# A change to a kernel

A Trainium2 kernel in raw Bass. Each change is traced through the code before it is run; then its result is given, and at the end why.

## The inputs

From the reference program:

~~~python
kernel_name = 'mk_gnn_preln_d4_gnn_r32_5a5eee'
~~~

The reference program's inputs, by name, type and shape:

~~~text
x: float32 [50000, 128]
src: int32 [50000]
dst: int32 [50000]
edge_weight: float32 [50000]
L0_gnn_W1: float32 [128, 128]
L0_gnn_b1: float32 [128]
L0_gnn_W2: float32 [128, 128]
L0_gnn_b2: float32 [128]
L1_gnn_W: float32 [128, 256]
L1_gnn_b: float32 [128]
L2_gnn_W_self1: float32 [128, 256]
L2_gnn_W_neigh1: float32 [128, 256]
L2_gnn_b1: float32 [256]
L2_gnn_W_self2: float32 [256, 128]
L2_gnn_W_neigh2: float32 [256, 128]
L2_gnn_b2: float32 [128]
L3_gnn_We1: float32 [257, 128]
L3_gnn_be1: float32 [128]
L3_gnn_We2: float32 [128, 128]
L3_gnn_be2: float32 [128]
L3_gnn_Wu1: float32 [256, 128]
L3_gnn_bu1: float32 [128]
L3_gnn_Wu2: float32 [128, 128]
L3_gnn_bu2: float32 [128]
L3_gnn_gamma: float32 [128]
L3_gnn_beta: float32 [128]
~~~

## The kernel

This version passes the check below. Parts that the changes do not touch are left out, as marked.

~~~python
from contextlib import ExitStack
import concourse.bass as bass
from concourse import mybir
F32 = mybir.dt.float32
F16 = mybir.dt.float16
BF16 = mybir.dt.bfloat16
I32 = mybir.dt.int32
ALU = mybir.AluOpType
ACT = mybir.ActivationFunctionType
ds = bass.ds
P = 128
NODES = 50000
EDGES = 50000
BLOCKS = 392
TILES = 392
NP = BLOCKS * P
PAD_NODE = NP - 1
STEPS = TILES + BLOCKS
US = 8
STEPW = 2 * US
WINS = STEPS // US
CH = 4
CHUNKS = TILES // CH
NLOADS = 24
TABW = [512, STEPS - 512, TILES]
Q4 = 4
BC = BLOCKS // Q4
GROUPS = BLOCKS // Q4
TURNS = GROUPS // 2
RING = 32
GC = 4
AGR = 52
W4 = Q4 * P
FULL = NODES // W4
STRIPES = GROUPS - 1
REST = (NODES - FULL * W4) // Q4
EPS = 1e-5
LEADE = 5
assert STEPS % US == 0 and WINS == GROUPS and TILES == GC * GROUPS and FULL == GROUPS - 1 and NODES % Q4 == 0
class Chain:
    def __init__(self, eng, sem):
        self.eng, self.sem, self.done, self.i, self.k, self.per = eng, sem, 0, None, 0, 0
    def turn(self, i, per, first=0):
        self.i, self.k, self.per, self.first = i, 0, per, first
    def over(self, n):
        assert self.k == 2 * self.per, (self.k, self.per)
        self.done += (n - self.first) * self.per
        self.i = None
    def mark(self, ins):
        ins.then_inc(self.sem, 1)
        if self.i is None:
            self.done += 1
            return self.done
        self.k += 1
        return self.i, self.per, self.done - self.first * self.per + self.k
    def made(self, less):
        if self.i is None:
            return self.done - less
        return self.i, self.per, self.done - self.first * self.per + self.k - less
    def after(self, mark):
        if not isinstance(mark, int):
            mark = mark[0] * mark[1] + mark[2]
        self.eng.wait_ge(self.sem, mark)
    def link(self, ins):
        self.after(self.mark(ins))
class Parity:
    odd = 0
    @staticmethod
    def of(i):
        return i % 2 if isinstance(i, int) else Parity.odd
def staggered(eng, parts, chain=None, links=0):
    parts = [part if len(part) == 3 else (*part, part[0]) for part in parts]
    ends = sorted((g + depth, k, g) for k, (lag, _, depth) in enumerate(parts) for g in range(GROUPS - lag, GROUPS))
    most = max(lag for lag, _, _ in parts)
    first = max(1, (most + 3) // 2)
    first += (TURNS - first) % 2
    assert first % 2 == 1
    for n in range(2 * first):
        for lag, do, _ in parts:
            if n >= lag:
                do(*divmod(n - lag, 2))
    with eng.Fori(first, TURNS - 1, 2) as i:
        if chain:
            chain.turn(i, 2 * links, first)
        for b in range(4):
            for lag, do, _ in parts:
                back, parity = divmod(b - lag, 2)
                Parity.odd = (1 + back) % 2
                do(i + back, parity)
        if chain:
            chain.over(TURNS)
    for _, k, g in ends:
        parts[k][1](*divmod(g, 2))
def program(nc, a, out):
    with ExitStack() as ctx, ExitStack() as early:
        def sb(name, shape, dt=F32):
            return ctx.enter_context(nc.sbuf_tensor(name, shape, dt))
        def tmp(name, shape, dt=F32):
            return early.enter_context(nc.sbuf_tensor(name, shape, dt))
        def sem(name):
            return ctx.enter_context(nc.semaphore(name))
        def pair(name):
            return [sem(f"{name}{k}") for k in range(2)]
        def dram(name, shape, dt=F32):
            return nc.dram_tensor(name, shape, dt).ap()
# ... lines 106 to 108 left out
        states = {d: dram(f"state{d}", [GROUPS, P, W4]) for d in (1, 2, 3, 4, 5)}
        own_d = dram("own_products", [GROUPS, P, 2 * W4])
        h5_d = dram("h5_turned", [GROUPS, P, W4])
        e_d = dram("messages", [(TILES + US) * P, P])
# ... lines 113 to 115 left out
        def rows(t, g):
            return t[0:(t.shape[0] // W4) * W4, :].rearrange("(g p j) d -> g p (j d)", j=Q4, p=P)[g]
        def striped(t, r):
            return t[0:STRIPES * W4, :].rearrange("(p s j) d -> p (s j d)", s=STRIPES, j=Q4)[:, ds(r, W4)]
        def node_rows(t, r):
            return t[ds(r, W4), :].rearrange("(p j) d -> p (j d)", j=Q4)
        def q(t):
            return t.rearrange("p (j d) -> p j d", j=Q4)
        def four(t):
            return t[:, :].rearrange("p (o d) -> p o d", o=1).broadcast_to([P, Q4, P])
# ... lines 126 to 137 left out
        SX = sb("SX", [P, 2, W4]); w2, b2bc = (SX[:, 0, k * P:(k + 1) * P] for k in range(2)); wlT = sb("wlT", [P, 2, P])
# ... lines 139 to 148 left out
        XZ = sb("XZ", [P, 4, W4]); XB = XZ[:, 0:2, :]; Z = XZ[:, 2:4, :]; HO = sb("HO", [P, 2, W4]); HT = sb("HT", [P, 2, W4])
        MS = HO[:, :, :].rearrange("p b (j d) -> p (b j) d", j=Q4)
        T12 = sb("T12", [P, 2, 2, W4]); T1 = T12[:, :, 0, :]; T2 = T12[:, :, 1, :]; src2T = sb("src2T", [P, TILES], I32)
        MV = sb("MV", [P, 2, Q4, 2]); ST = sb("ST", [P, 2, Q4, 6]); SC = sb("SC", [P, 2, Q4]); BI = sb("BI", [P, 2, Q4]); SD = sb("SD", [P, 2, Q4]); epsc = sb("epsc", [P, 1])
        src_o = tmp("src_o", [P, TILES], I32); dst_o = tmp("dst_o", [P, TILES], I32); ew_o = tmp("ew_o", [P, TILES])
# ... lines 154 to 183 left out
        pack = [tmp(f"pack{k}", [P, CH, 4], I32) for k in range(2)]
        e_in = tmp("e_in", [BC, Q4, P * 4], I32); e_f = tmp("e_f", [BC, P]); e_dst = tmp("e_dst", [BC, Q4, P])
        sel = tmp("sel", [BC, 2, STEPS])
        wl = tmp("wl", [P, 2 * P]); we2 = tmp("we2", [P, P]); we2T = tmp("we2T", [P, P]); be2col = tmp("be2col", [P, 1])
        ones = tmp("ones", [P, P]); zero = tmp("zero", [P, P])
        lb_rest = tmp("lb_rest", [P, P]); lbbc = tmp("lbbc", [P, P]); w1 = tmp("w1", [P, P]); lb_part = tmp("lb_part", [P, 3, P], BF16)
        iota_f = tmp("iota_f", [P, STEPS]); nsrc = tmp("nsrc", [P, BLOCKS]); tab_q = tmp("tab_q", [1, WINS, STEPW], I32)
        sg_hi = oh_bk[:, CH:2 * CH, :]
        scx, bix = steps_c, dclamp
        early.close()
        M = sb("M", [P, RING, P])
        AG = sb("AG", [P, (AGR + 1) * W4])
        OH = sb("OH", [P, 2 * US, P])
        H = sb("H", [P, 2, 2, W4])
        ES = sb("ES", [P, 2, W4])
        RB = [w42[0:1, :, :, :].rearrange("p h k d -> p (h k d)"), w31[0:1, :, :].rearrange("p h d -> p (h d)")]
        banks = ctx.enter_context(nc.psum_tensor("banks", [P, 8 * W4], F32))
        ps = [banks[:, k * W4:(k + 1) * W4] for k in range(8)]
        pt = ps[4]
        lanes_p, b1_p = (ps[7][:, k * P:(k + 1) * P] for k in range(2))
        s_clamp = sem("degrees_clamped"); s_pow = sem("roots_made"); s_sb = sem("sign_biases_made"); s_sg = sem("signs_made"); s_df = sem("steps_differenced"); s_const = sem("consts_made"); s_cv = sem("consts_cast"); s_load = sem("edges_loaded")
        s_pad = sem("padding_set"); s_w = sem("weights_loaded")
        s_oh = sem("hist_onehots"); s_so = sem("source_onehots"); s_hist = sem("hist_columns")
        s_deg = sem("degrees_read"); s_cnt = sem("block_counts")
        s_cd = sem("count_diag"); s_cr = sem("count_rows"); s_pr = sem("precedence"); s_ro = sem("rank_sums")
        s_pm = sem("permutation"); s_dt = sem("degrees_turned"); s_dd = sem("degrees_turned_read"); s_dp = sem("degrees_permuted")
        s_dg = sem("degree_rank_order"); s_dgt = sem("degree_rows"); s_dgc = sem("degree_rows_read"); s_dr = sem("degree_rows_stored")
        s_tabm = sem("table_products"); s_ge = sem("table_masks")
        s_diag = sem("diag_made"); s_base = sem("rank_bases"); s_rk = sem("rank_onehots")
        s_rank = sem("rank_products"); s_rr = sem("rank_reads"); s_pack = pair("rows_packed")
        s_scat = pair("rows_placed"); s_el = sem("sorted_loaded"); s_ec = sem("sorted_cast")
        s_et = sem("sorted_turned"); s_er = sem("sorted_read"); s_sel = sem("tile_masks"); s_selm = sem("tile_products")
        s_rel = sem("walk_ready"); s_wt = sem("weights_turned"); s_ezero = sem("message_tail_zeroed"); s_tq = sem("message_steps_stored"); s_steps = sem("message_steps_loaded")
        tiles_ready = sem("tiles_ready"); win_done = sem("windows_done"); oh_ready = sem("onehots_ready")
        ev_act = sem("sums_copied"); ev_first = sem("first_sums_copied")
        chunk_in = [sem(f"chunk_gathered{k}") for k in range(RING // GC)]
        idx_own = sem("indices_copied")
        paced = sem("paced")
        link_v = sem("vector_link")
        s_x1 = sem("x_biased"); s_own = sem("own_products_made"); s_oa = sem("own_first_copied"); s_ob = sem("own_second_copied"); s_as = sem("hidden_summed"); s_rgc = sem("inverse_rows_read"); s_rst = sem("inverse_rows_stored"); s_ms = sem("tiles_in_steps")
        rl = pair("inverse_rows_loaded")
        s_var = sem("variances_made"); s_sd = sem("deviations_made"); s_pre = sem("rows_prepared"); s_ho = sem("rows_normed"); s_tr = sem("rows_turned"); s_ht = sem("turned_copied")
        s_mm = sem("products_made"); s_t1 = sem("table_copied"); s_t2 = sem("state_added")
        s_mma = sem("hidden_products"); s_hid = sem("hidden_made"); s_fin = sem("output_made")
        s_row = sem("rows_scaled")
        s_es = sem("edges_summed"); s_gl = sem("messages_made")
        in_ = pair("rows_loaded"); late = pair("late_loaded")
        st = pair("table_stored"); sv = pair("state_stored"); sh = pair("turned_stored")
        est = pair("messages_stored"); etl = pair("messages_loaded")
        ONE = {"pre": [1, 1, 1, 1, 0, 1, 1], "var": [1, 0, 1, 1, 0, 1, 1], "sd": [1, 0, 1, 1, 0, 1, 1], "ho": [1, 1, 1, 1, 0, 1, 0], "tr": [1, 1, 1, 1, 0, 1, 1], "ht": [1] * 7,
               "mm": [1, 1, 1, 0, 1, 1, 1], "t1": [1, 1, 1, 0, 1, 1, 0], "t2": [0, 0, 1, 0, 1, 1, 0],
               "row": [0, 0, 1, 1, 0, 1, 0], "mma": [0, 0, 0, 0, 1, 0, 1], "hid": [0, 0, 0, 0, 1, 0, 1]}
        TURN = {"in": [16, 16, 16, 16, 32, 16, 32], "late": [0, 0, 0, 0, 16, 0, 16], "st": [16] * 7,
                "sv": [0, 16, 16, 16, 16, 16, 0], "sh": [0, 0, 0, 16, 0, 16, 0]}
        def at(d, w):
            return GROUPS * sum(ONE[w][:d])
        def turns(d, w, i=0):
            return i * TURN[w][min(d, 6)] + TURNS * sum(TURN[w][:d])
        def need(eng, s, value):
            if not isinstance(value, int) or value > 0:
                eng.wait_ge(s, value)
        def settled(eng, d):
            for what, sems in (("st", st), ("sv", sv), ("sh", sh)):
                for k in range(2):
                    need(eng, sems[k], turns(d + 1, what))
        why = "counts of edges and blocks bound every entry"
        def entries(eng, table, n, most):
            return [nc.s_assert_within(v, 0, most, skip_runtime_bounds_check_because=why) for v in
                    nc.values_load_multi_w_load_instructions(table, engines=[eng.engine], min_val=0, max_val=most,
                                                             skip_runtime_bounds_check_because=why)[1]]
        def held(i, b):
            k = i % (AGR // 2)
            return AG[:, ds(k * (2 * W4) + b * W4, W4)]
        def rows_of(i, b):
            return XZ[:, 2 * Parity.of(i) + b, :]
        def by_vector(b):
            return CH - 1 - b
        def Z4(i, b):
            return H[:, Parity.of(i), b, :]
        def half_of(d, b, k):
            if d == 4:
                return [ps[7 - 3 * h].rearrange("p (j k d) -> p j k d", j=2, k=2)[:, :, k, :] for h in range(2)]
            return [banks[:, 5 * W4:7 * W4].rearrange("p (j k d) -> p j k d", j=Q4, k=2)[:, :, k, :]]
        def both(b):
            return T12[:, b, :, :].rearrange("p k x -> p (k x)")
        def parts_of(d, b, k):
            if d == 5:
                return [both(b).rearrange("p (j k d) -> p j k d", j=Q4, k=2)[:, :, k, :]]
            t = q(T12[:, b, k, :])
            return [t[:, 2 * h:2 * h + 2, :] for h in range(2)] if d == 4 else [t]
        block = ctx.enter_context(nc.Block())
        def stand(eng):
            eng.sem_inc(paced, 1)
        @block.sync
        def _(sp):
            even = EDGES // P
            left = EDGES - even * P
            sp.wait_ge(s_pad, 3)
            for t, name in ((src_o, "src"), (dst_o, "dst"), (ew_o, "edge_weight")):
                sp.dma_start(t[:, 0:even], a[name][0:even * P].rearrange("(p c) -> p c", c=even)).then_inc(s_load, 16)
            for t, name in ((src_o, "src"), (dst_o, "dst"), (ew_o, "edge_weight")):
                sp.dma_start(t[0:left // 2, even:even + 2], a[name][even * P:EDGES].rearrange("(p c) -> p c", c=2)).then_inc(s_load, 16)
            sp.wait_ge(s_const, 3)
            sp.dma_start(e_d[TILES * P:(TILES + US) * P].rearrange("(t p) d -> p t d", p=P),
                         zero[:, :].rearrange("p (t d) -> p t d", t=1).broadcast_to([P, US, P])).then_inc(s_ezero, 16)
            def rest(d):
                return (a["x"] if d < 6 else out)[FULL * W4:NODES].rearrange("(p j) d -> p (j d)", j=Q4)
            def load0(i, b):
                g = 2 * i + b
                need(sp, s_ho, g - 3)
                stand(sp)
                need(sp, s_var, g - 1)
                stand(sp)
                if isinstance(g, int) and g == FULL:
                    sp.dma_start(rows_of(i, b)[0:REST, :], rest(0)).then_inc(in_[b], 16)
                    return
                sp.dma_start(rows_of(i, b), striped(a["x"], g * W4)).then_inc(in_[b], 16)
            def store0(i, b):
                sp.wait_ge(s_t1, 2 * i + b + 1)
                stand(sp)
                sp.dma_start(rows(tabs[0], 2 * i + b), T1[:, b, :]).then_inc(st[b], 16)
            def spot(g, most):
                return entries(sp, tab_s[0:1, ds(g, 1)], 1, most * W4)[0]
            sp.wait_ge(s_dgc, 1)
            sp.dma_start(deg_row.rearrange("(k c) p -> c k p", k=Q4), q(dgT[:, :])).then_inc(s_dr, 16)
            sp.wait_ge(s_rgc, 1)
            sp.dma_start(rdr_row.rearrange("(k c) p -> c k p", k=Q4), q(rgT[:, :])).then_inc(s_rst, 16)
            staggered(sp, [(1, load0), (9, store0)])
            sp.wait_ge(s_rel, 1)
            sp.dma_start(steps_d[:, :, :], tab_q[:, :, :]).then_inc(s_tq, 16)
            sp.wait_ge(s_tq, 16)
            sp.sem_inc(s_tq, 1)
            def placed(d, table, buf, ready, done):
                def do(i, b):
                    g = 2 * i + b
                    sp.wait_ge(ready[0], g + (at(d, ready[1]) + 1))
                    stand(sp)
                    sp.dma_start(node_rows(table, spot(g, FULL)), buf[:, b, :]).then_inc(done[b], 16)
                return do
            def whole_rows(d, table, buf, ready, done):
                def do(i, b):
                    g = 2 * i + b
                    sp.wait_ge(ready[0], g + (at(d, ready[1]) + 1))
                    stand(sp)
                    sp.dma_start(table[g], Z4(i, b) if buf is H else buf[:, b, :]).then_inc(done[b], 16)
                return do
            def loaded(d, table, buf, free, done):
                def do(i, b):
                    g = 2 * i + b
                    need(sp, free[0], g + (at(d, free[1]) - 1))
                    stand(sp)
                    sp.dma_start(buf[:, b, :] if len(buf.shape) == 3 else buf[:, b, 0, :], table[g]).then_inc(done[b], 16)
                return do
            def kept(d, what, sems):
                for k in range(2):
                    sp.wait_ge(sems[k], turns(d + 1, what))
            def load1(i, b):
                g = 2 * i + b
                need(sp, s_x1, g - 1)
                stand(sp)
                if isinstance(g, int) and g == FULL:
                    sp.dma_start(XB[0:REST, b, :], rest(1)).then_inc(in_[b], 16)
                    return
                sp.dma_start(XB[:, b, :], striped(a["x"], spot(g, FULL - 1))).then_inc(in_[b], 16)
            def store1(i, b):
                sp.wait_ge(s_x1, 2 * i + b + 1)
                stand(sp)
                sp.dma_start(states[1][2 * i + b], T2[:, b, :]).then_inc(sv[b], 16)
            staggered(sp, [(1, load1), (3, store1), (5, placed(1, tabs[1], T1, (s_t1, "t1"), st))])
            kept(1, "sv", sv)
            staggered(sp, [(1, loaded(2, states[1], XB, (s_row, "row"), in_), -1.2), (5, placed(2, tabs[0], T1, (s_t1, "t1"), st), 2.7), (5, whole_rows(2, states[2], T2, (s_t2, "t2"), sv), 2.8)])
            kept(2, "sv", sv)
            def store_own(i, b):
                g = 2 * i + b
                sp.wait_ge(s_oa, g + 1)
                stand(sp)
                sp.wait_ge(s_ob, g + 1)
                stand(sp)
                sp.dma_start(own_d[g], both(b)).then_inc(sh[b], 16)
            def load_own(i, b):
                g = 2 * i + b
                need(sp, s_as, g - 1)
                stand(sp)
                sp.dma_start(Z[:, b, :], own_d[g][:, 0:W4]).then_inc(in_[b], 16)
                sp.dma_start(SX[:, b, :], own_d[g][:, W4:2 * W4]).then_inc(in_[b], 16)
            staggered(sp, [(3, placed(3, tabs[1], HO, (s_ho, "ho"), st), 1.8), (0, loaded(3, states[2], XB, (s_row, "row"), in_)),
                           (2, whole_rows(3, states[3], H, (s_var, "var"), sv), 0.9), (6, store_own, 5)])
            def placed5(i, b):
                g = 2 * i + b
                sp.wait_ge(s_t1, g + (at(5, "t1") + 1))
                stand(sp)
                sp.wait_ge(s_t2, g + (at(5, "t2") + 1))
                stand(sp)
                sp.dma_start(node_rows(pairs.rearrange("(n k) d -> n (k d)", k=2), spot(g, FULL)), both(b)).then_inc(st[b], 16)
            kept(3, "sv", sv)
            kept(3, "sh", sh)
            sp.wait_ge(s_rst, 16)
            def scales4(i, b):
                g = 2 * i + b
                need(sp, s_ht, g + (at(4, "ht") - 1))
                stand(sp)
                sp.dma_start(ES[:, b, :], rdr_row.rearrange("(g j) p -> g (j p)", j=Q4)[ds(g, 1), :].broadcast_to([P, W4])).then_inc(rl[b], 16)
            staggered(sp, [(0, scales4), (1, load_own), (3, loaded(4, states[3], XB, (s_t2, "t2"), late)),
                           (5, placed(4, tabs[0], T1, (s_t1, "t1"), st)), (5, whole_rows(4, states[4], T2, (s_t2, "t2"), sv))])
            kept(4, "sv", sv)
            staggered(sp, [(0, loaded(5, states[4], XB, (s_row, "row"), in_)), (1, whole_rows(5, states[5], H, (s_var, "var"), sv), 0.9),
                           (3, placed5, 2.7)])
            kept(5, "sv", sv)
            kept(5, "sh", sh)
            sp.wait_ge(s_ezero, 16)
            sp.wait_ge(s_dr, 16)
            sp.wait_ge(win_done, 5 * WINS)
            sp.dma_start(tab_p[:, :, :], steps_d[:, :, :]).then_inc(s_steps, 16)
            def store_edges(i, b):
                c = 2 * i + b
                sp.wait_ge(s_gl, c + 1)
                stand(sp)
                sp.dma_start(e_d.rearrange("(c t p) d -> c p t d", t=GC, p=P)[c], q(ES[:, b, :])).then_inc(est[b], 16)
            def load_edges(i, b):
                w = 2 * i + b
                for k in range(2):
                    if isinstance(w, int):
                        sp.wait_ge(est[k], 16 * min((w + 3 - k) // 2, TURNS))
                    else:
                        sp.wait_ge(est[k], i * 16 + 16 * ((b + 3 - k) // 2))
                        stand(sp)
                need(sp, win_done, w + (WINS * 5 - 1))
                stand(sp)
                t0 = entries(sp, tab_t0[0:1, ds(w, 1)], 1, (TILES - 1) * P)[0]
                sp.dma_start(M[:, (2 + b) * US:(3 + b) * US, :], e_d[ds(t0, US * P), :].rearrange("(t p) d -> p t d", p=P)).then_inc(etl[b], 16)
            def late6(i, b):
                g = 2 * i + b
                need(sp, s_fin, g - 1)
                stand(sp)
                sp.dma_start(XB[:, b, :], states[5][g]).then_inc(late[b], 16)
            def load6(i, b):
                g = 2 * i + b
                need(sp, s_mma, g + (at(6, "mma") - 1))
                stand(sp)
                sp.dma_start(H[:, b, 0, :], h5_d[g]).then_inc(in_[b], 16)
                sp.dma_start(RB[b], deg_row.rearrange("(g j) p -> g (j p)", j=Q4)[ds(g, 1), :]).then_inc(in_[b], 16)
            def store6(i, b):
                g = 2 * i + b
                sp.wait_ge(s_fin, g + 1)
                stand(sp)
                if isinstance(g, int) and g == FULL:
                    sp.dma_start(rest(6), T2[0:REST, b, :]).then_inc(st[b], 16)
                    return
                sp.dma_start(striped(out, spot(g, FULL - 1)), T2[:, b, :]).then_inc(st[b], 16)
            staggered(sp, [(LEADE + 3, load6), (0, store_edges), (3, load_edges), (LEADE + 5, late6), (LEADE + 7, store6)])
            for k in range(2):
                sp.wait_ge(st[k], turns(7, "st"))
        @block.gpsimd
        def _(pool):
# ... lines 438 to 468 left out
            def gather(table, idx, slot, done):
                nc.gpsimd.indirect_dma_start(out=M[:, slot, :], out_offset=None, in_=table,
                                             in_offset=bass.IndirectOffsetOnAxis(ap=idx, axis=0)).then_inc(done, 16)
            copied = [0]
            def lists(turn, h, both):
                col = turn * (16 * GC) + h * (8 * GC)
                n = 8 * GC if not isinstance(turn, int) or turn < GROUPS // 16 else (GROUPS % 16) * GC
                last = nc.gpsimd.tensor_copy(six[h][:, 0:n], (src2T if both else srcT)[:, ds(col, n)])
                if both:
                    last = nc.gpsimd.tensor_copy(dix[h][:, 0:n], dstT[:, ds(col, n)])
                last.then_inc(idx_own, 1)
            def phase(ph, table):
                for k in range(2):
                    pool.wait_ge(st[k], turns(ph + 1, "st"))
                edge = ph == 5
                per = 2 if edge else RING // GC
                def arrived(c, turn):
                    k = (c - 1) % per
                    uses = [5 * (13 if j < 2 else 12) for j in range(8)] if edge else [ph * (13 if j < 2 else 12) for j in range(8)]
                    back, c1 = (turn, c - 1) if c else (turn - 1, 15)
                    value = back * (64 * (16 // per)) + 64 * (c1 // per + 1)
                    pool.wait_ge(chunk_in[k], value + 64 * uses[k])
                    if edge:
                        pool.wait_ge(chunk_in[per + k], value + 64 * uses[per + k])
                    pool.sem_inc(tiles_ready, GC)
# ... lines 494 to 547 left out
        def _(act):
            def copy(dst_, src_):
                return nc.scalar.activation(dst_, src_, ACT.Copy)
            def normed(d, src_):
                def do(i, b):
                    g = 2 * i + b
                    act.wait_ge(s_pre, g + (at(d, "pre") + 1))
                    need(act, s_tr, g + (at(d, "tr") - 1))
                    if d == 3:
                        need(act, st[b], turns(3, "st", i))
                    for j in range(Q4):
                        cell = q(rows_of(i, b) if d == 0 else Z4(i, b) if d in (2, 3, 5) else src_[:, b, :])[:, j, :]
                        if d == 0:
                            last = nc.scalar.activation(q(HO[:, b, :])[:, j, :], cell, ACT.Relu, bias=bix[:, ds(g * Q4 + j, 1)], scale=scx[:, ds(g * Q4 + j, 1)])
                        elif d == 1:
                            last = nc.scalar.activation(q(HO[:, b, :])[:, j, :], cell, ACT.Relu, bias=0.0, scale=nsr[:, ds(g * Q4 + j, 1)])
                        else:
                            last = nc.scalar.activation(q(HO[:, b, :])[:, j, :], cell, ACT.Relu, bias=BI[:, b, j:j + 1], scale=SC[:, b, j:j + 1])
                    last.then_inc(s_ho, 1)
                return do
            def deviations(d, free):
                def do(i, b):
                    g = 2 * i + b
                    act.wait_ge(s_var, g + (at(d, "var") + 1))
                    need(act, free[0], g + free[1] - 1)
                    nc.scalar.activation(SD[:, b, :], MV[:, b, :, 1], ACT.Sqrt, bias=epsc[:, 0:1]).then_inc(s_sd, 1)
                return do
            def turned(d):
                def do(i, b):
                    g = 2 * i + b
                    act.wait_ge(s_tr, g + (at(d, "tr") + 1))
                    if d == 6:
                        need(act, s_mma, g + (at(d, "mma") - 1))
                    elif d != 3:
                        need(act, s_mm, g + (at(d, "mm") - 1))
                    if d == 3:
                        need(act, s_own, g - 1)
                    if d == 5:
                        need(act, sh[b], turns(d, "sh", i))
                    copy(HT[:, b, :], ps[3] if d == 0 else pt).then_inc(s_ht, 1)
                return do
            def turned_stored(d, table):
                def do(i, b):
                    g = 2 * i + b
                    act.wait_ge(s_ht, g + (at(d, "ht") + 1))
                    act.dma_start(table[g], HT[:, b, :]).then_inc(sh[b], 16)
                return do
            def product(d):
                def do(i, b):
                    g = 2 * i + b
                    act.wait_ge(s_mm, g + (at(d, "mm") + 1))
                    need(act, st[b], turns(d, "st", i))
                    from_ = [q(ps[6 + b] if d == 0 else ps[5 + b])] if d < 2 else half_of(d, b, 0)
                    for part, bank in zip(parts_of(d, b, 0), from_):
                        last = copy(part, bank)
                    last.then_inc(s_t1, 1)
                return do
            def sums(ph):
                def do(i, b):
                    w = 2 * i + b
                    spot = entries(act, tab_a[0:1, ds(w, 1), :].rearrange("o w k -> o (w k)"), 4, AGR * W4)
                    spot[0:2] = [nc.s_assert_within(x, 0, 3 * W4, skip_runtime_bounds_check_because=why) for x in spot[0:2]]
                    act.wait_ge(win_done, w + (WINS * ph + 1))
                    used = {2: "var", 3: "var", 4: "ht", 5: "var"}.get(ph + 1, "pre")
                    need(act, {"var": s_var, "ht": s_ht, "pre": s_pre}[used], w + (at(ph + 1, used) - 2))
                    need(act, ev_act, w + WINS * ph)
                    copy(AG[:, ds(spot[2], W4)], banks[:, ds(spot[0], W4)]).then_inc(ev_first, 1)
                    copy(AG[:, ds(spot[3], W4)], banks[:, ds(spot[1], W4)]).then_inc(ev_act, 1)
                return do
            def signs(i, b):
                g = 2 * i + b
                for c in range(by_vector(b)):
                    col = g * CH + c
                    need(act, s_hist, col - 3)
                    nc.scalar.activation(sg_lo[:, c, :], iota_f[:, 0:P], ACT.Sign, bias=slo[:, ds(col, 1)])
                    nc.scalar.activation(sg_hi[:, c, :], iota_f[:, 0:BLOCKS], ACT.Sign, bias=shi[:, ds(col, 1)]).then_inc(s_sg, 1)
            bc = lambda v: v.rearrange("(o n) -> o n", o=1).broadcast_to([P, P])
            loads = [
                (w1[:, :], a["L0_gnn_W1"]), (w2[:, :], a["L0_gnn_W2"]), (wl[:, :], a["L1_gnn_W"]),
                (ws1[:, :], a["L2_gnn_W_self1"]), (wn1[:, :], a["L2_gnn_W_neigh1"]),
                (w42[:, :, 0, :], a["L2_gnn_W_neigh2"].rearrange("(h p) n -> p h n", h=2)),
                (w42[:, :, 1, :], a["L2_gnn_W_self2"].rearrange("(h p) n -> p h n", h=2)),
                (we1[:, :, :], a["L3_gnn_We1"][0:2 * P].rearrange("(h p) n -> p h n", h=2)),
                (we2[:, :], a["L3_gnn_We2"]),
                (wu1[:, :, :], a["L3_gnn_Wu1"].rearrange("(h p) n -> p h n", h=2)),
                (wu2[:, :], a["L3_gnn_Wu2"]),
                (lbbc[:, :], bc(a["L1_gnn_b"])),
                (sb2bc[:, :], bc(a["L2_gnn_b2"])), (be1bc[:, :], bc(a["L3_gnn_be1"])), (bu2bc[:, :], bc(a["L3_gnn_bu2"])),
                (be2col[:, :], a["L3_gnn_be2"].rearrange("(p o) -> p o", o=1)),
                (b1col[:, :], a["L2_gnn_b1"].rearrange("(h p) -> p h", h=2)),
                (bu1col[:, :], a["L3_gnn_bu1"].rearrange("(p o) -> p o", o=1)),
                (b1bc[:, :], bc(a["L0_gnn_b1"])), (b2bc[:, :], bc(a["L0_gnn_b2"])),
                (we1c[:, :], a["L3_gnn_We1"][2 * P:2 * P + 1].broadcast_to([P, P])),
                (gam[:, :], bc(a["L3_gnn_gamma"])), (bet[:, :], bc(a["L3_gnn_beta"])),
            ]
            assert len(loads) == NLOADS - 1
            for dst_, src_ in loads:
                act.dma_start(dst_, src_, allow_slow_non_contiguous=True).then_inc(s_w, 16)
            act.wait_ge(s_sb, 1)
            staggered(act, [(0, signs)])
            act.wait_ge(s_clamp, 1)
            for t in (nsrc, nsr, ndr):
                last = nc.scalar.activation(t[:, :], t[:, :], ACT.Sqrt)
            last.then_inc(s_pow, 1)
            staggered(act, [(3, deviations(0, (s_pre, at(0, "pre")))), (9, product(0)), (7, turned(0)), (5, normed(0, None))])
            act.wait_ge(s_rel, 1)
            act.wait_ge(s_tq, 17)
            settled(act, 0)
            staggered(act, [(0, sums(0)), (2, turned(1)), (1, normed(1, Z)), (3, product(1))])
            settled(act, 1)
            staggered(act, [(4, normed(2, None), 1.2), (1, sums(1), -0.8), (3, deviations(2, (s_pre, at(2, "pre"))), 1.0), (4, turned(2), 1.9), (5, product(2), 2.5)])
            def own_first(i, b):
                g = 2 * i + b
                act.wait_ge(s_own, g + 1)
                need(act, sh[b], turns(3, "sh", i))
                copy(T12[:, b, 0, :], ps[5]).then_inc(s_oa, 1)
            settled(act, 2)
            staggered(act, [(1, sums(2), -0.8), (5, turned(3), 2.4), (3, deviations(3, (s_pre, at(3, "pre"))), 1.0), (7, own_first, 4.6), (3, normed(3, None), 1.2)])
            def hidden4(i, b):
                g = 2 * i + b
                act.wait_ge(s_as, g + 1)
                nc.scalar.activation(H[:, b, 0, :], H[:, b, 0, :], ACT.Relu, bias=b1col[:, 0:1])
                nc.scalar.activation(H[:, b, 1, :], H[:, b, 1, :], ACT.Relu, bias=b1col[:, 1:2]).then_inc(s_hid, 1)
            def step_tiles(i, b):
                w = 2 * i + b
                v = nc.values_load_multi_w_load_instructions(
                    tab_p[0:1, ds(w, 1), :].rearrange("o w k -> o (w k)"), engines=[act.engine], min_val=0, max_val=1 << 28,
                    skip_runtime_bounds_check_because=why)[1]
                rows_at = [nc.s_assert_within(x, 0, (RING - 1) * P, skip_runtime_bounds_check_because=why) for x in v[0:8]]
                act.wait_ge(tiles_ready, ((v[15] >> 16) & 511) + (TILES * 3 + 1))
                act.wait_ge(win_done, w + WINS * 3)
                for k in range(US):
                    last = copy(MS[:, k, :], M[:, :, :].rearrange("p t d -> p (t d)")[:, ds(rows_at[k], P)])
                last.then_inc(s_ms, 1)
            settled(act, 3)
            staggered(act, [(6, product(4)), (0, step_tiles), (1, sums(3)), (4, hidden4)])
            settled(act, 4)
            staggered(act, [(4, normed(5, None), 1.2), (1, sums(4), -0.8), (3, deviations(5, (s_pre, at(5, "pre"))), 1.0), (4, turned(5), 1.9), (5, product(5), 2.5), (4, turned_stored(5, h5_d), 2.6)])
            def messages(i, b):
                c = 2 * i + b
                act.wait_ge(s_es, c + 1)
                nc.scalar.activation(ES[:, b, :], ES[:, b, :], ACT.Gelu).then_inc(s_gl, 1)
            def hidden6(i, b):
                g = 2 * i + b
                act.wait_ge(s_mma, g + (at(6, "mma") + 1))
                need(act, s_mm, g + (at(6, "mm") - 1))
                nc.scalar.activation(H[:, b, 1, :], ps[5], ACT.Gelu, bias=bu1col[:, 0:1]).then_inc(s_hid, 1)
            def copied6(i, b):
                g = 2 * i + b
                full_ = min(g + 2, WINS) if isinstance(g, int) else g + 2
                act.wait_ge(ev_act, full_ + WINS * 5)
                need(act, s_tr, g + (at(6, "tr") - 1))
                copy(T1[:, b, :], held(i, b)).then_inc(s_pre, 1)
            settled(act, 5)
            staggered(act, [(1, messages), (LEADE + 5, hidden6), (LEADE + 2, copied6), (LEADE, sums(5)), (LEADE + 6, deviations(6, (s_fin, 0))), (LEADE + 3, turned(6))])
        @block.tensor
        def _(pe):
            mm = nc.tensor.matmul
            pe.wait_ge(s_cv, 4)
            pe.wait_ge(s_w, 16 * (NLOADS - 1))
            for h in range(2):
                nc.tensor.transpose(ps[6][:, h * P:(h + 1) * P], wl[:, h * P:(h + 1) * P], ident[:, :])
            nc.tensor.transpose(ps[6][:, 2 * P:3 * P], we2[:, :], ident[:, :]).then_inc(s_wt, 1)
# ... lines 711 to 762 left out
            def ranked(i, b):
                g = 2 * i + b
                for k in range(CH):
                    c = b * CH + k
                    bank = ps[4 + c % 2][:, 0:BLOCKS]
                    pe.wait_ge(s_rk, g * CH + (k + 1))
                    pe.wait_ge(s_rr, g * CH + (k + 1))
                    mm(bank, ones_h[:, :], oh_bk[:, (c - 1) % (2 * CH), :], start=False, stop=False, skip_group_check=True)
                    mm(bank, lower_h[:, :], oh_bk[:, (c - 2) % (2 * CH), :], start=False, stop=False, skip_group_check=True)
                    mm(bank, upper_h[:, :], oh_bk[:, c, :], start=False, stop=False, skip_group_check=True).then_inc(s_rank, 1)
# ... lines 773 to 865 left out
            def own3(i, b):
                g = 2 * i + b
                pe.wait_ge(s_ht, g + (at(3, "ht") + 1))
                need(pe, s_oa, g)
                need(pe, s_ob, g)
                for h in range(2):
                    last = mm(ps[5 + h], ws1[:, h * P:(h + 1) * P], HT[:, b, :], start=True, stop=True)
                last.then_inc(s_own, 1)
            staggered(pe, [(0, walk(2)), (4, turn_rows(3, HO), 1.9), (6, own3, 3.2)])
            def hidden4(i, b):
                g = 2 * i + b
                pe.wait_ge(s_ht, g + (at(4, "ht") + 1))
                need(pe, s_as, g)
                for h in range(2):
                    last = mm(ps[5 + h], wn1[:, h * P:(h + 1) * P], HT[:, b, :], start=True, stop=True)
                last.then_inc(s_mma, 1)
            def out4(i, b):
                g = 2 * i + b
                pe.wait_ge(s_hid, g + (at(4, "hid") + 1))
                need(pe, s_t1, g + at(4, "t1"))
                need(pe, s_t2, g + at(4, "t2"))
                for j in range(Q4):
                    half = ps[7 - 3 * (j // 2)][:, (j % 2) * 2 * P:(j % 2 + 1) * 2 * P]
                    for h in range(2):
                        last = mm(half, q(H[:, b, h, :])[:, j, :], w42[:, h, :, :].rearrange("p k d -> p (k d)"), start=(h == 0), stop=(h == 1))
                last.then_inc(s_mm, 1)
            staggered(pe, [(0, walk(3)), (3, hidden4), (4, out4)])
            staggered(pe, [(0, walk(4)), (4, products(5, we1[:, :, :].rearrange("p k d -> p (k d)")), 2.1), (3, turn_rows(5, HO), 1.7)])
            def hidden6(i, b):
                g = 2 * i + b
                pe.wait_ge(s_ht, g + (at(6, "ht") + 1))
                pe.wait_ge(in_[b], turns(6, "in", i) + 32)
                need(pe, s_hid, g + at(6, "hid"))
                need(pe, s_var, g + (at(6, "var") - 1))
                for j in range(Q4):
                    mm(q(ps[6 + b])[:, j, :], q(H[:, b, 0, :])[:, j, :], ident[:, :], start=(j == 0), stop=False, skip_group_check=True)
                mm(ps[5], wu1[:, 0, :], H[:, b, 0, :], start=True, stop=False)
                mm(ps[5], wm[:, :], HT[:, b, :], start=False, stop=False)
                mm(ps[5], cm[:, :], RB[b], start=False, stop=True).then_inc(s_mma, 1)
            def out6(i, b):
                g = 2 * i + b
                pe.wait_ge(s_hid, g + (at(6, "hid") + 1))
                for j in range(Q4):
                    last = mm(q(ps[6 + b])[:, j, :], q(H[:, b, 1, :])[:, j, :], wu2[:, :], start=False, stop=True, skip_group_check=True)
                last.then_inc(s_mm, 1)
            staggered(pe, [(0, walk(5)), (3, turn_rows(6, T1)), (4, hidden6), (5, out6)])
        @block.vector
        def _(dve):
# ... lines 914 to 979 left out
            def spread(d, b, src_, into=None):
                for j in range(Q4):
                    last = v.bn_stats(ST[:, b, j, :], q(src_)[:, j, :])
                link(last)
                stand(dve)
                for j in range(Q4):
                    last = v.bn_aggr(MV[:, b, j, :] if into is None else into[j], ST[:, b, j, :])
                return last
            def hist(i, b):
                g = 2 * i + b
                for c in range(CH):
                    col = g * CH + c
                    need(dve, s_hist, col - 3)
                    v.tensor_scalar(oh_lo[:, c, :], iota_h[:, 0:P], dlo[:, ds(col, 1)], None, ALU.is_equal)
                    v.tensor_scalar(oh_hi[:, c, :], iota_h[:, :], dhi[:, ds(col, 1)], None, ALU.is_equal).then_inc(s_oh, 1)
                    if c >= by_vector(b):
                        v.tensor_scalar(sg_lo[:, c, :], iota_h[:, 0:P], slo[:, ds(col, 1)], 0.5, ALU.add, ALU.is_equal)
                        v.tensor_scalar(sg_hi[:, c, :], iota_h[:, :], shi[:, ds(col, 1)], 0.5, ALU.add, ALU.is_equal).then_inc(s_so, 1)
# ... lines 998 to 1061 left out
            def rank_onehot(col, c):
                v.tensor_scalar(oh_bk[:, c % (2 * CH), :], iota_h[:, :], dhi[:, ds(col, 1)], None, ALU.is_equal).then_inc(s_rk, 1)
# ... lines 1064 to 1070 left out
            def rank(k):
                def do(i, b):
                    g = 2 * i + b
                    c = b * CH + k
                    rank_onehot(g * CH + (k + 1), c + 1)
                    dve.wait_ge(s_rank, g * CH + (k + 1))
                    v.tensor_tensor_reduce(junk[:, c % 2, :], ps[4 + c % 2][:, 0:BLOCKS], oh_bk[:, c, :], 1.0, 0.0,
                                           ALU.mult, ALU.add, posf[:, c:c + 1]).then_inc(s_rr, 1)
                return do
            marks0 = {}
            def stats0(i, b):
                dve.wait_ge(in_[b], turns(0, "in", i) + 16)
                for j in range(Q4):
                    last = v.bn_stats(ST[:, b, j, :], q(rows_of(i, b))[:, j, :])
                marks0["stats"] = chain.mark(last)
            def variances0(i, b):
                chain.after(marks0["stats"])
                stand(dve)
                for j in range(Q4):
                    last = v.bn_aggr(MV[:, b, j, :], ST[:, b, j, :])
                last.then_inc(s_var, 1)
            def roots0(i, b):
                g = 2 * i + b
                dve.wait_ge(s_sd, g + 1)
                marks0["roots"] = chain.mark(v.reciprocal(scx[:, ds(g * Q4, Q4)], SD[:, b, :]))
            def scales0(i, b):
                g = 2 * i + b
                chain.after(marks0["roots"])
                marks0["scales"] = chain.mark(v.tensor_tensor(scx[:, ds(g * Q4, Q4)], scx[:, ds(g * Q4, Q4)], nsrc[:, ds(g * Q4, Q4)], ALU.mult))
            def offsets0(i, b):
                g = 2 * i + b
                chain.after(marks0["scales"])
                v.scalar_tensor_tensor(bix[:, ds(g * Q4, Q4)], MV[:, b, :, 0], -1.0, scx[:, ds(g * Q4, Q4)], ALU.mult, ALU.mult).then_inc(s_pre, 1)
            def placed_rows(i, b):
                g = 2 * i + b
                dve.wait_ge(s_rr, g * CH + (CH + 2))
                need(dve, s_scat[b], i * (16 * CH))
                v.tensor_copy(pack[b][:, :, :], edge4[:, ds(g * CH, CH), :])
                v.tensor_copy(pos_i[b][:, :], posf[:, b * CH:(b + 1) * CH]).then_inc(s_pack[b], 1)
# ... lines 1110 to 1196 left out
            def biased1(i, b):
                dve.wait_ge(in_[b], turns(1, "in", i) + 16)
                need(dve, sv[b], turns(1, "sv", i))
                v.tensor_tensor(q(T2[:, b, :]), q(XB[:, b, :]), four(b2bc), ALU.add).then_inc(s_x1, 1)
            def constants():
                for row, what in ((lanes_p, lane), (b1_p, b1bc)):
                    last = v.tensor_copy(row, what[:, :])
                link(last)
            def onehots(ph):
                def do(i, b):
                    w = 2 * i + b
                    need(dve, win_done, w + (WINS * ph - 1))
                    lanes = (lanes_p if ph in (0, 1, 2, 4) else lane[:, :]).rearrange("p (o d) -> p o d", o=1).broadcast_to([P, US, P])
                    ids = dstrel[:, ds(w * US, US)].rearrange("p (s o) -> p s o", o=1).broadcast_to([P, US, P])
                    v.tensor_tensor(OH[:, b * US:(b + 1) * US, :], lanes, ids, ALU.is_equal).then_inc(oh_ready, 1)
                return do
            def summed(ph, g):
                full_ = min(g + 2, WINS) if isinstance(g, int) else g + 2
                dve.wait_ge(ev_act, full_ + WINS * ph)
            def scaled(i, b, col, other, into):
                g = 2 * i + b
                sums_at = held(i, b)
                for j in range(Q4):
                    last = v.scalar_tensor_tensor(q(into)[:, j, :], q(sums_at)[:, j, :], col[:, ds(g * Q4 + j, 1)],
                                                  other(j), ALU.mult, ALU.add)
                return last
            def pre1(i, b):
                g = 2 * i + b
                summed(0, g)
                need(dve, s_ho, g + (at(1, "ho") - 1))
                scaled(i, b, ndr, lambda j: b1_p, Z[:, b, :]).then_inc(s_pre, 1)
# ... lines 1228 to 1237 left out
            def walked(d, col):
                marks = {}
                def roots(i, b):
                    g = 2 * i + b
                    dve.wait_ge(s_sd, g + (at(d, "sd") + 1))
                    need(dve, s_ho, g + (at(d, "ho") - 1))
                    marks["roots"] = chain.mark(v.reciprocal(SC[:, b, :], SD[:, b, :]))
                def offsets(i, b):
                    chain.after(marks["roots"])
                    v.scalar_tensor_tensor(BI[:, b, :], MV[:, b, :, 0], -1.0, SC[:, b, :], ALU.mult, ALU.mult).then_inc(s_pre, 1)
                def summed_rows(i, b):
                    g = 2 * i + b
                    summed(d - 1, g)
                    dve.wait_ge(in_[b], turns(d, "in", i) + TURN["in"][d])
                    need(dve, s_ho, g + (at(d, "ho") - 3))
                    if d in (3, 5):
                        need(dve, sv[b], turns(d, "sv", i) - TURN["sv"][d])
                    scaled(i, b, col, lambda j: q(XB[:, b, :])[:, j, :], Z4(i, b)).then_inc(s_row, 1)
                def stats(i, b):
                    dve.wait_ge(s_row, 2 * i + b + (at(d, "row") + 1))
                    stand(dve)
                    for j in range(Q4):
                        last = v.bn_stats(ST[:, b, j, :], q(Z4(i, b))[:, j, :])
                    marks["stats"] = chain.mark(last)
                def variances(i, b):
                    chain.after(marks["stats"])
                    stand(dve)
                    for j in range(Q4):
                        last = v.bn_aggr(MV[:, b, j, :], ST[:, b, j, :])
                    last.then_inc(s_var, 1)
                return roots, offsets, summed_rows, stats, variances
            def added(d, other, done, what):
                def do(i, b):
                    g = 2 * i + b
                    dve.wait_ge(s_t1, g + (at(d, "t1") + 1))
                    need(dve, done[b], turns(d, what, i))
                    for part, bank, more in zip(parts_of(d, b, 1), half_of(d, b, 1), other(i, b)):
                        last = v.tensor_tensor(part, bank, more, ALU.add)
                    last.then_inc(s_t2, 1)
                return do
            settled(dve, 1)
            roots, offsets, summed_rows, stats, variances = walked(2, ndr)
            staggered(dve, [(4, summed_rows, 0.3), (4, stats, 0.4), (4, variances, 0.5), (0, onehots(1)), (4, roots, 1.1), (4, offsets, 1.15),
                            (6, added(2, lambda i, b: [q(Z4(i, b))], sv, "sv"), 2.55)], chain, 2)
            settled(dve, 2)
            def own_second(i, b):
                g = 2 * i + b
                dve.wait_ge(s_own, g + 1)
                need(dve, sh[b], turns(3, "sh", i))
                v.tensor_copy(T12[:, b, 1, :], ps[6]).then_inc(s_ob, 1)
            def hidden_sums(i, b):
                g = 2 * i + b
                dve.wait_ge(in_[b], turns(4, "in", i) + 32)
                dve.wait_ge(s_mma, g + (at(4, "mma") + 1))
                need(dve, s_mm, g + (at(4, "mm") - 1))
                v.tensor_tensor(H[:, b, 0, :], ps[5], Z[:, b, :], ALU.add)
                v.tensor_tensor(H[:, b, 1, :], ps[6], SX[:, b, :], ALU.add).then_inc(s_as, 1)
            roots, offsets, summed_rows, stats, variances = walked(3, rdr)
            staggered(dve, [(4, summed_rows, 0.3), (4, stats, 0.4), (4, variances, 0.5), (0, onehots(2)), (4, roots, 1.1), (4, offsets, 1.15), (7, own_second, 4.6)], chain, 2)
            settled(dve, 3)
            def pre4(i, b):
                g = 2 * i + b
                summed(3, g)
                dve.wait_ge(rl[b], i * 16 + 16)
                need(dve, s_mma, g + (at(4, "mma") - 1))
                v.tensor_tensor(HT[:, b, :], held(i, b), ES[:, b, :], ALU.mult).then_inc(s_ht, 1)
            def based4(i, b):
                dve.wait_ge(late[b], turns(4, "late", i) + 16)
                link(v.tensor_tensor(q(XB[:, b, :]), q(XB[:, b, :]), four(sb2bc), ALU.add))
            staggered(dve, [(0, onehots(3)), (6, added(4, lambda i, b: [q(XB[:, b, :])[:, 2 * h:2 * h + 2, :] for h in range(2)], sv, "sv")), (4, hidden_sums), (2, pre4), (5, based4)], chain, 1)
            settled(dve, 4)
            constants()
            roots, offsets, summed_rows, stats, variances = walked(5, rdr)
            staggered(dve, [(4, summed_rows, 0.3), (4, stats, 0.4), (4, variances, 0.5), (0, onehots(4)), (4, roots, 1.1), (4, offsets, 1.15),
                            (6, added(5, lambda i, b: [four(be1bc)], st, "st"), 2.55)], chain, 2)
            settled(dve, 5)
            def edges6(i, b):
                c = 2 * i + b
                dve.wait_ge(tiles_ready, c * GC + (TILES * 5 + GC))
                need(dve, est[b], i * 16)
                for j in range(GC):
                    last = v.scalar_tensor_tensor(q(ES[:, b, :])[:, j, :], we1c[:, :], ewT[:, ds(c * GC + j, 1)],
                                                  M[:, b * GC + j, :], ALU.mult, ALU.add)
                link(last)
                v.tensor_tensor(q(ES[:, b, :]), q(ES[:, b, :]), M[:, (2 + b) * GC:(3 + b) * GC, :], ALU.add).then_inc(s_es, 1)
            def updated(i, b):
                g = 2 * i + b
                dve.wait_ge(s_mm, g + (at(6, "mm") + 1))
                link(v.tensor_tensor(q(Z[:, b, :]), q(ps[6 + b]), four(bu2bc), ALU.add))
                spread(6, b, Z[:, b, :]).then_inc(s_var, 1)
            def final(i, b):
                g = 2 * i + b
                dve.wait_ge(s_sd, g + (at(6, "sd") + 1))
                v.reciprocal(SC[:, b, :], SD[:, b, :])
                dve.wait_ge(late[b], turns(6, "late", i) + 16)
                for j in range(Q4):
                    v.tensor_tensor(q(XB[:, b, :])[:, j, :], q(XB[:, b, :])[:, j, :], bet[:, :], ALU.add)
                need(dve, st[b], turns(6, "st", i))
                for j in range(Q4):
                    last = v.scalar_tensor_tensor(q(T2[:, b, :])[:, j, :], q(Z[:, b, :])[:, j, :], MV[:, b, j, 0:1], gam[:, :], ALU.subtract, ALU.mult)
# ... lines 1338 to 1341 left out
            L = LEADE
            staggered(dve, [(0, edges6), (L + 6, updated), (L - 1, onehots(5)), (L + 7, final)], chain, 4)
_INS = ["x", "src", "dst", "edge_weight", "L0_gnn_W1", "L0_gnn_b1", "L0_gnn_W2", "L0_gnn_b2", "L1_gnn_W",
# ... lines 1345 to 1347 left out
def kernel(**inputs):
# ... lines 1349 to 1353 left out
    for name in _INS:
        arr = _np.ascontiguousarray(inputs[name])
        arrays[f"in_{name}"] = arr
        args[name] = nc.dram_tensor(f"in_{name}", arr.shape, mybir.dt.from_np(arr.dtype), kind="ExternalInput").ap()
    out = nc.dram_tensor("out_0", (NODES, P), F32, kind="ExternalOutput").ap()
# ... lines 1359 to 1362 left out
~~~

## The check

Each version is built for the chip and then run in the instruction-level simulator with its race detector on. The run must end, and the outputs must be finite and agree with the reference within bounds. A version can fail by a data race, a semaphore race, a deadlock, NaN or inf, wrong values, a read of memory that it has not written, or a refusal by the build. The simulator fills memory that was never written with NaN and refuses most reads of bytes that still belong to an earlier tile.

## Change 1, to the kernel above

~~~diff
--- before.py
+++ after.py
@@ -228,13 +228,13 @@
         s_row = sem("rows_scaled")
         s_es = sem("edges_summed"); s_gl = sem("messages_made")
         in_ = pair("rows_loaded"); late = pair("late_loaded")
-        st = pair("table_stored"); sv = pair("state_stored"); sh = pair("turned_stored")
+        st = pair("table_stored"); sv = pair("state_stored"); sh = pair("turned_stored"); os_ = [pair(f"own_products_stored{k}") for k in range(2)]
         est = pair("messages_stored"); etl = pair("messages_loaded")
         ONE = {"pre": [1, 1, 1, 1, 0, 1, 1], "var": [1, 0, 1, 1, 0, 1, 1], "sd": [1, 0, 1, 1, 0, 1, 1], "ho": [1, 1, 1, 1, 0, 1, 0], "tr": [1, 1, 1, 1, 0, 1, 1], "ht": [1] * 7,
                "mm": [1, 1, 1, 0, 1, 1, 1], "t1": [1, 1, 1, 0, 1, 1, 0], "t2": [0, 0, 1, 0, 1, 1, 0],
                "row": [0, 0, 1, 1, 0, 1, 0], "mma": [0, 0, 0, 0, 1, 0, 1], "hid": [0, 0, 0, 0, 1, 0, 1]}
         TURN = {"in": [16, 16, 16, 16, 32, 16, 32], "late": [0, 0, 0, 0, 16, 0, 16], "st": [16] * 7,
-                "sv": [0, 16, 16, 16, 16, 16, 0], "sh": [0, 0, 0, 16, 0, 16, 0]}
+                "sv": [0, 16, 16, 16, 16, 16, 0], "sh": [0, 0, 0, 0, 0, 16, 0]}
         def at(d, w):
             return GROUPS * sum(ONE[w][:d])
         def turns(d, w, i=0):
@@ -242,7 +242,13 @@
         def need(eng, s, value):
             if not isinstance(value, int) or value > 0:
                 eng.wait_ge(s, value)
+        def own_stored(eng):
+            for k in range(2):
+                for b in range(2):
+                    eng.wait_ge(os_[k][b], 32 * ((TURNS + 1 - k) // 2))
         def settled(eng, d):
+            if d == 3:
+                own_stored(eng)
             for what, sems in (("st", st), ("sv", sv), ("sh", sh)):
                 for k in range(2):
                     need(eng, sems[k], turns(d + 1, what))
@@ -266,6 +272,8 @@
             return [banks[:, 5 * W4:7 * W4].rearrange("p (j k d) -> p j k d", j=Q4, k=2)[:, :, k, :]]
         def both(b):
             return T12[:, b, :, :].rearrange("p k x -> p (k x)")
+        def own(i, b, k):
+            return (Z, SX)[k][:, b, :] if Parity.of(i) else T12[:, b, k, :]
         def parts_of(d, b, k):
             if d == 5:
                 return [both(b).rearrange("p (j k d) -> p j k d", j=Q4, k=2)[:, :, k, :]]
@@ -359,7 +367,8 @@
                 stand(sp)
                 sp.wait_ge(s_ob, g + 1)
                 stand(sp)
-                sp.dma_start(own_d[g], both(b)).then_inc(sh[b], 16)
+                for k in range(2):
+                    sp.dma_start(own_d[g][:, k * W4:(k + 1) * W4], own(i, b, k)).then_inc(os_[Parity.of(i)][b], 16)
             def load_own(i, b):
                 g = 2 * i + b
                 need(sp, s_as, g - 1)
@@ -376,7 +385,7 @@
                 stand(sp)
                 sp.dma_start(node_rows(pairs.rearrange("(n k) d -> n (k d)", k=2), spot(g, FULL)), both(b)).then_inc(st[b], 16)
             kept(3, "sv", sv)
-            kept(3, "sh", sh)
+            own_stored(sp)
             sp.wait_ge(s_rst, 16)
             def scales4(i, b):
                 g = 2 * i + b
@@ -659,8 +668,8 @@
             def own_first(i, b):
                 g = 2 * i + b
                 act.wait_ge(s_own, g + 1)
-                need(act, sh[b], turns(3, "sh", i))
-                copy(T12[:, b, 0, :], ps[5]).then_inc(s_oa, 1)
+                need(act, os_[Parity.of(i)][b], 16 * (i - Parity.of(i)))
+                copy(own(i, b, 0), ps[5]).then_inc(s_oa, 1)
             settled(act, 2)
             staggered(act, [(1, sums(2), -0.8), (5, turned(3), 2.4), (3, deviations(3, (s_pre, at(3, "pre"))), 1.0), (7, own_first, 4.6), (3, normed(3, None), 1.2)])
             def hidden4(i, b):
@@ -1283,8 +1292,8 @@
             def own_second(i, b):
                 g = 2 * i + b
                 dve.wait_ge(s_own, g + 1)
-                need(dve, sh[b], turns(3, "sh", i))
-                v.tensor_copy(T12[:, b, 1, :], ps[6]).then_inc(s_ob, 1)
+                need(dve, os_[Parity.of(i)][b], 16 * (i - Parity.of(i)))
+                v.tensor_copy(own(i, b, 1), ps[6]).then_inc(s_ob, 1)
             def hidden_sums(i, b):
                 g = 2 * i + b
                 dve.wait_ge(in_[b], turns(4, "in", i) + 32)
~~~

### Trace

1. The hunks in order.
   - Four new semaphores `os_[k][b]`, and `TURN["sh"][3]` goes from 16 to 0.
   - New `own_stored(eng)`, called by `settled` when `d == 3`.
   - New `own(i, b, k)`: `T12[:, b, k, :]` on even turns, `Z[:, b, :]` or `SX[:, b, :]` on odd ones.
   - `store_own`: one DMA of `both(b)` becomes two of W4 columns, each adding 16 to `os_[parity][b]`.
   - `kept(3, "sh", sh)` becomes `own_stored(sp)`.
   - `own_first` (ScalarE, ps[5]) and `own_second` (VectorE, ps[6]) wait on `os_` and write `own(i, b, ...)`.

2. Constants: GROUPS = 392 // 4 = 98, TURNS = 49, so i runs 0..48. Even turns number 25 and odd turns 24. Each visit adds 2 × 16 = 32 to one semaphore. The finals are `os_[0][b]` = 800 and `os_[1][b]` = 768. `own_stored` asks 32 * ((49+1-0)//2) = 32 * 25 = 800 and 32 * ((49+1-1)//2) = 32 * 24 = 768. The totals agree exactly.

3. Per-turn waits: `16 * (i - Parity.of(i))`.
   - i=0 gives 0 and i=1 gives 0, skipped by `need` where they are ints.
   - i=2 gives 32 on `os_[0]`: turn 0 stored. i=3 gives 32 on `os_[1]`: turn 1 stored.
   - i=24 gives 384 = 12 visits (turns 0, 2, ..., 22).
   - i=47 gives 16*46 = 736 = 23 visits (turns 1..45). i=48 gives 768 = 24 visits (turns 0..46).
   In each case the count equals all earlier users of the same buffer.

4. Is the parity right inside `Fori`? `first` is asserted odd and the step is 2, so i is odd; `Parity.odd = (1 + back) % 2` is set just before each `do(i + back, parity)`. ScalarE has max lag 7: (7+3)//2 = 5, (49-5)%2 = 0, so first = 5. For lag 7, b=0, divmod(-7, 2) = (-4, 1), odd = (-3)%2 = 1, and i-4 = 1 on the first pass is odd. For b=1, divmod(-6, 2) = (-3, 0), odd = 0, and i-3 = 2 is even. SyncE has lag 6: (6+3)//2 = 4, plus (49-4)%2 = 1, gives 5, and b=0 gives back = -3, odd = 0, turn 2. The engines agree on which buffer and semaphore a turn uses. The prologue and the `ends` list pass ints, where `i % 2` is used.

5. Does the register form cause trouble? For turn 1 in the loop the wait value is 16*(1-1) = 0, never negative, and a wait for at least 0 is met at once. `16 * expr` has the form of `2 * i`, and subtraction appears as `g - 1`. The expression is of kinds the file already builds.

6. Can a wait be met by the wrong increments? The Trainium skill's DMA page warns that two DMAs in flight on one semaphore can fill each other's count, and only the full amount proves landing. Here the two DMAs of one visit do share a semaphore, but every wait is a multiple of 32, all of that visit. Could the visit of turn i+2 add early? Its DMAs sit after `sp.wait_ge(s_oa, g + 1)` and `sp.wait_ge(s_ob, g + 1)`, and both producers of those counts first waited for every previous visit on that semaphore. So at most one visit is outstanding above each awaited multiple, and partial completion cannot reach it. The final 800 and 768 are whole totals.

7. Deadlock question: the old wait required the store of turn i-1 and the new one requires i-2. SyncE, TensorE (`own3`), ScalarE and VectorE keep their queue order, and the stores still need only `s_oa` and `s_ob`. Each new wait is weaker than the old, so no new cycle forms in the phase. `own_stored(sp)` comes after all phase-3 stores have been issued.

8. PSUM: `own3` waits `need(pe, s_oa, g)` and `need(pe, s_ob, g)` before rewriting ps[5] and ps[6]. ScalarE reads only ps[5] and VectorE only ps[6]. Bank access stays ordered even though the copies may now run a turn earlier.

9. `Z` in phase 3: who else touches it? `Z` is XZ[:, 2:4]; phase 0 loads it through `rows_of`, phase 1 writes it in `pre1` and reads it in `normed(1, Z)`. Phases 2 and 3 use `Z4`, which is `H`, and `XB`, which is XZ[:, 0:2]. ScalarE itself did the phase-1 reads, after `s_pre` for the VectorE writes. Before phase 3, `settled(act, 2)` stands. No overlap is left here.

10. `SX` in phase 3: `w2, b2bc` lie in SX[:, 0, 0:256]. `b2bc` is read by `biased1` on VectorE in phase 1, the same engine that now writes SX, and the phase-1 state stores that follow it were awaited in `settled(dve, 1)`. The reader of `w2` is in the left-out products. It holds L0's second weight, whose place is the phase-1 product; TensorE's reads there lead through `s_mm` and `s_t1` to the `st` stores that VectorE awaited. Whether left-out declarations place another alias in SX cannot be seen; `wlT` on the same line has its own tensor, and the printed code claims all of SX only in phase 4.

11. Store operands: `own_d[g][:, k * W4:(k + 1) * W4]` is the same slicing as `load_own`, and the source is [P, 512] F32, 2 KiB per partition. k=0 carries `Z` or T1, written by ScalarE; k=1 carries `SX` or T2, written by VectorE; `load_own` reads the halves back in that order. Halves 0 and 1 match `ps[5]` and `ps[6]`, as `hidden_sums` expects. Both stores stand behind both marks, so each byte is written before it is read.

12. Phase 4 start: `load_own` writes `Z` and `SX` and reads `own_d`. `own_stored(sp)` precedes it in SyncE's order, so all stores have finished reading `Z` and `SX` and have landed in DRAM. `product(4)` and `added(4)` reuse T12 after `settled(act, 3)` and `settled(dve, 3)`, which now include `own_stored`. That replaces the wait removed with `sh`.

13. Phase 5 use of `sh`: `turns(5, "sh", i)` = 16*i + 49*0, and the semaphore really starts at 0 now because phase 3 no longer raises it. `turned_stored` adds 16 per turn, so turn 1 waits 16. `kept(5, "sh", sh)` asks 49*16 = 784, the true total. `settled(·, 3)` and `settled(·, 4)` ask 0 for `sh` and skip through `need`; `settled(act, 5)` and `settled(dve, 5)` ask 784. Consistent.

14. Resources: the printed semaphores come to about 104, and four more stay below the 256 on the core, of which some are reserved. No SBUF is added. The name `own` collides with nothing printed.

15. Weighing: counts, parities, buffer lifetimes and the phase boundary all close. The riskiest new access is VectorE writing `SX[:, b, :]` on odd turns of phase 3, over the bytes of `w2` and `b2bc`; it is ordered after its phase-1 readers by `settled(dve, 1)`, and before the phase-4 load by `own_stored(sp)`. What remains is an unseen alias in left-out declarations. The forecast is that the version passes.

Verdict before the run: it passes the check (chance of passing: 88 in 100).

### Result

The version passed the check.

## Why change 1 passed

A near version failed with a semaphore race:

~~~text
SemaphoreRace: Activation (I-10765) waits for semaphore $198 turned_stored0 >= 1504, which can be met by SP (I-1389) (incremented it to 1488), SP (I-1390) (incremented it to 1504) and also by SP (I-1424) (incremented it to 1520), SP (I-1425) (incremented it to 1536): on hardware the wait may pass after either.
~~~

From that version to this one (the hunks that bear on the fault; 3 others are left out):

~~~diff
--- before.py
+++ after.py
@@ -229,5 +229,5 @@
         s_es = sem("edges_summed"); s_gl = sem("messages_made")
         in_ = pair("rows_loaded"); late = pair("late_loaded")
-        st = pair("table_stored"); sv = pair("state_stored"); sh = pair("turned_stored")
+        st = pair("table_stored"); sv = pair("state_stored"); sh = pair("turned_stored"); os_ = [pair(f"own_products_stored{k}") for k in range(2)]
         est = pair("messages_stored"); etl = pair("messages_loaded")
         ONE = {"pre": [1, 1, 1, 1, 0, 1, 1], "var": [1, 0, 1, 1, 0, 1, 1], "sd": [1, 0, 1, 1, 0, 1, 1], "ho": [1, 1, 1, 1, 0, 1, 0], "tr": [1, 1, 1, 1, 0, 1, 1], "ht": [1] * 7,
@@ -363,5 +369,5 @@
                 stand(sp)
                 for k in range(2):
-                    sp.dma_start(own_d[g][:, k * W4:(k + 1) * W4], own(i, b, k)).then_inc(sh[b], 16)
+                    sp.dma_start(own_d[g][:, k * W4:(k + 1) * W4], own(i, b, k)).then_inc(os_[Parity.of(i)][b], 16)
             def load_own(i, b):
                 g = 2 * i + b
@@ -663,5 +669,5 @@
                 g = 2 * i + b
                 act.wait_ge(s_own, g + 1)
-                need(act, sh[b], turns(3, "sh", i) - TURN["sh"][3])
+                need(act, os_[Parity.of(i)][b], 16 * (i - Parity.of(i)))
                 copy(own(i, b, 0), ps[5]).then_inc(s_oa, 1)
             settled(act, 2)
@@ -1287,5 +1293,5 @@
                 g = 2 * i + b
                 dve.wait_ge(s_own, g + 1)
-                need(dve, sh[b], turns(3, "sh", i) - TURN["sh"][3])
+                need(dve, os_[Parity.of(i)][b], 16 * (i - Parity.of(i)))
                 v.tensor_copy(own(i, b, 1), ps[6]).then_inc(s_ob, 1)
             def hidden_sums(i, b):
~~~

The weak point is a wait that lags one turn behind the newest store. With two buffers per half, turn i+1's stores may be issued while turn i+2 still waits for turn i's.

The near version counted both on one `sh[b]`, waiting for `turns(3, "sh", i) - TURN["sh"][3]` = 32·i − 32. At i = 48, b = 0 that is 1504. Turn 46's two stores bring the count to 1488 and 1504 (I-1389, I-1390), and turn 47's to 1520 and 1536 (I-1424, I-1425). Nothing orders those later stores after the ScalarE wait I-10765 or after turn 46's increments, which the message reports. By the DMA skill page, engines finish independently, so early completions of the later store can fill the count.

Here `then_inc(os_[Parity.of(i)][b], 16)` gives each buffer its own semaphore. The wait is `16 * (i - Parity.of(i))`, 768 at i = 48, which is all 24 earlier even visits. Turn 47 counts on `os_[1][b]`. The next visit on `os_[0][b]` is turn 48's, issued only after `s_oa` and `s_ob`, whose producers have passed their own `os_` waits. No foreign increment can therefore meet a pending wait.

On a chip. No chip run of this version is shown, and a pass in the simulator leaves that open.

The trace in hindsight. The forecast was right. Step 6 decided it: it asked whether a later visit could add early and closed that with the `s_oa` and `s_ob` waits in `store_own`. Steps 3 and 4 supplied the per-parity counts and the agreement of parity across engines.

Recounted: finals 800 and 768, waits 384, 736 and 768, phase-5 total 784, and 104 printed semaphores before the four new ones.

Step 10 rested on left-out lines for the reader of `w2` and for other possible aliases of `SX`. The pass shows that the simulator found no conflict there.

To carry over. When a buffer is doubled and its reuse wait is relaxed from the last DMA to the one before, check whether the newer DMA counts on the same semaphore, and if it does, whether it is ordered after the wait or after the increments that the wait counts. Check also whether the next DMA on each semaphore is issued only after every wait for the previous total has passed, or after the increments that make up that total.
